# A change to a kernel

A Trainium2 kernel in raw Bass. Each change is traced through the code before it is run; then its result is given, and at the end why.

## The inputs

The reference program's inputs, by name, type and shape:

~~~text
x: float32 [4, 256, 128]
ctx_1024: float32 [4, 512, 128]
mask_BxS2_bk0: bool [4, 512]
mask_BxSxS2_bk1: bool [4, 256, 512]
L0_xattn_Wq: float32 [128, 128]
L0_xattn_bq: float32 [128]
L0_xattn_Wkv: float32 [256, 128]
L0_xattn_bkv: float32 [256]
L0_xattn_qn_w: float32 [8]
L0_xattn_qn_b: float32 [8]
L0_xattn_kn_w: float32 [8]
L0_xattn_kn_b: float32 [8]
L0_xattn_Wo: float32 [128, 128]
L0_xattn_bo: float32 [128]
L0_ffn_Wq: float32 [128, 128]
L0_ffn_bq: float32 [128]
L0_ffn_Wk: float32 [128, 128]
L0_ffn_bk: float32 [128]
L0_ffn_Wv: float32 [128, 128]
L0_ffn_bv: float32 [128]
L0_ffn_Wo: float32 [128, 128]
L0_ffn_bo: float32 [128]
L0_ffn_gW: float32 [128, 8]
L0_ffn_gb: float32 [8]
L0_ffn_W1: float32 [8, 128, 256]
L0_ffn_b1: float32 [8, 256]
L0_ffn_W2: float32 [8, 256, 128]
L0_ffn_b2: float32 [8, 128]
L0_ffn_ln1_g: float32 [128]
L0_ffn_ln1_b: float32 [128]
L0_ffn_ln2_g: float32 [128]
L0_ffn_ln2_b: float32 [128]
L1_xattn_Wq: float32 [128, 16, 8]
L1_xattn_bq: float32 [16, 8]
L1_xattn_Wk: float32 [128, 16, 8]
L1_xattn_bk: float32 [16, 8]
L1_xattn_Wv: float32 [128, 16, 8]
L1_xattn_bv: float32 [16, 8]
L1_xattn_Wo: float32 [16, 8, 128]
L1_xattn_bo: float32 [128]
L1_ffn_w_router: float32 [128, 8]
L1_ffn_b_router: float32 [8]
L1_ffn_w1: float32 [8, 128, 512]
L1_ffn_b1: float32 [8, 512]
L1_ffn_w2: float32 [8, 512, 128]
L1_ffn_b2: float32 [8, 128]
~~~

## The kernel

This version passes the check below. Parts that the changes do not touch are left out, as marked.

~~~python
import concourse.bass as bass
from concourse import mybir
from contextlib import ExitStack
F32 = mybir.dt.float32
BF16 = mybir.dt.bfloat16
U8 = mybir.dt.uint8
U32 = mybir.dt.uint32
ALU = mybir.AluOpType
ACT = mybir.ActivationFunctionType
AX = mybir.AxisListType
P = 128
B, SQ, SK, D = 4, 256, 512, 128
H, DH = 16, 8
TOK = B * SQ
NT = TOK // P
HU = 4
UPB = H // HU
UNITS = B * UPB
QT = SQ // P
E = 8
CH = 512
QPART = (0, 0, 0, 1, 1, 2)
KPART = (0, 1, 2, 0, 1, 0)
K_RUNS = ((0, 3), (3, 2), (5, 1))
ROW_MASK, ROW_MAX = 64, 96
KROWS = ROW_MAX + 1
VW = 32
MASKED = -(2.0 ** 99)
LOWEST = -3.0e38
ONES_PAIR = 1.0019378662109375
MINUS_ONES_PAIR = -1.0058441162109375
ISQ = DH ** -0.5
class Phase:
    def __init__(self, name, nk, sem, qk_norm, mask):
        self.name, self.nk, self.qk_norm, self.mask = name, nk, qk_norm, mask
# ... lines 36 to 46 left out
        self.proj_ready = s("proj_ready")
        self.u_ready = qk_norm and s("u_ready")
        self.cent_ready = qk_norm and s("cent_ready")
        self.sq_ready = qk_norm and s("sq_ready")
        self.var_ready = qk_norm and s("var_ready")
        self.sd_ready = qk_norm and s("sd_ready")
        self.full_ready = s("full_ready")
        self.hi_ready = s("hi_ready")
# ... lines 55 to 58 left out
        self.placed = s("placed")
        self.maskrow_placed = mask != "full" and s("maskrow_placed")
        self.v_ps = s("v_ps")
        self.v_ready = s("v_ready")
        self.v_masked = mask == "key" and s("v_masked")
        self.vcur_ready = s("vcur_ready")
        self.mcur_ready = mask == "full" and s("mcur_ready")
        self.max_ps = s("max_ps")
        self.max_done = s("max_done")
        self.max_half = mask == "full" and s("max_half")
        self.max_col = mask == "full" and s("max_col")
        self.max_row = s("max_row")
        self.max_placed = [s(f"max_placed{r}") for r in range(2)]
        self.st_ps = s("st_ps")
        self.exp_done = s("exp_done")
        self.pv_done = s("pv_done")
        self.o_ready = s("o_ready")
        self.ot_ps = s("ot_ps")
        self.rd_ready = s("rd_ready")
        self.norm_done = s("norm_done")
        self.att_ps = s("att_ps")
        self.att_ready = s("att_ready")
        self.out_ps = s("out_ps")
        self.out_done = s("out_done")
def batches(a, j):
    kind, c = a.jobs[j]
    w = a.kw if kind == "k" else SQ
    return range(c * CH // w, (c + 1) * CH // w), w
def kept_total(a, j):
    return sum(16 * len(batches(a, i)[0]) for i in range(j % 2, j + 1, 2))
def placed_total(a):
    return sum(16 * len(batches(a, j)[0]) * len(K_RUNS if a.jobs[j][0] == "k" else QPART)
               for j in range(len(a.jobs)))
class NormSemaphores:
    def __init__(self, sem):
        self.var_ready = sem("norm_var_ready")
        self.sd_ready = sem("norm_sd_ready")
        self.done = sem("norm_done")
        self.t_ps = sem("norm_t_ps")
        self.t_ready = sem("norm_t_ready")
class Norm:
    def __init__(self, i, halves_before, tiles_before, shared):
        self.i, self.half0, self.tile0 = i, halves_before, tiles_before
        self.var_ready, self.sd_ready, self.done = shared.var_ready, shared.sd_ready, shared.done
        self.t_ps, self.t_ready = shared.t_ps, shared.t_ready
class GateSemaphores:
    def __init__(self, sem):
        self.logit_ps = sem("gate_logit_ps")
        self.shifted = sem("gate_shifted")
        self.gate_exp = sem("gate_exp")
        self.weight_ready = sem("gate_weight_ready")
        self.wt_ps = sem("gate_wt_ps")
        self.wt_ready = sem("gate_wt_ready")
        self.b2_ps = sem("gate_b2_ps")
        self.acc_ready = sem("gate_acc_ready")
class Moe:
    def __init__(self, i, ft, sem, gates, act, topk):
        self.i, self.ft, self.act, self.topk, self.gates = i, ft, act, topk, gates
        s = lambda what: sem(f"moe{i}_{what}")
        self.small_loaded = s("small_loaded")
        self.w_loaded = [s(f"w_loaded{r}") for r in range(2)]
        self.up_ps = s("up_ps")
        self.hid_ready = s("hid_ready")
        self.down_ps = s("down_ps")
        self.down_done = s("down_done")
def build(nc, I, out):
    ctx = ExitStack()
    with ctx:
        sb = lambda name, shape, dt=F32: ctx.enter_context(nc.sbuf_tensor(name, shape, dt))
        sem = lambda name: ctx.enter_context(nc.semaphore(name))
        PS = ctx.enter_context(nc.psum_tensor("PS", [P, 8, CH], F32))
        Kop = sb("Kop", [P, B * H, SK], BF16)
        Qop = sb("Qop", [P, B * H, SQ], BF16)
        Kself = Kop[:].rearrange("p a (c k) -> p (a c) k", k=SQ)[:, 0:B * H, :]
        scratch = sb("scratch", [P, 16 * CH])
        X = sb("X", [P, NT, D])
        XN = sb("XN", [P, NT, D])
        XB = sb("XB", [P, NT, D])
        xT = sb("xT", [P, TOK])
        ctxT = sb("ctxT", [P, B * SK])
        att = sb("att", [P, B, QT, D])
        parts = sb("parts", [P, 2, 3, CH], BF16)
        Vall = sb("Vall", [P, B * H, 4, DH + 1])
        Vcur = sb("Vcur", [P, 2, 4, HU, VW])
        mqk = sb("mqk", [P, B * QT, SK], BF16)
        mkq = sb("mkq", [P, B * 2, 2 * SQ], BF16)
        osb = sb("osb", [P, 2, SQ])
        mcur = sb("mcur", [P, 2, QT, SK], BF16)
        junk = parts[:].rearrange("p r s c -> p (r s) c")
        mstf = sb("mstf", [P, 2, 32])
        gate = sb("gate", [P, 2, 4])
        mst = sb("mst", [P, 2, 32], BF16)
        mtr = sb("mtr", [P, 2, 32], BF16)
        ident = sb("ident", [P, P])
        identb = sb("identb", [P, P], BF16)
        cmat = sb("cmat", [P, P])
# ... lines 155 to 163 left out
        eps6 = sb("eps6", [P, 1])
        rden = sb("rden", [P, 2, QT * HU])
        gl = [sb(f"gl{i}", [P, NT, E]) for i in range(4)]
        g8 = sb("g8", [P, NT, 8])
# ... lines 168 to 174 left out
        W = {}
# ... lines 176 to 191 left out
        maskrow_raw = scratch[0:1, 10 * CH:11 * CH].bitcast(U8)
        mkq_raw = scratch[:, 14 * CH:16 * CH].bitcast(U8).rearrange("p (b c) -> p b c", c=2 * SQ)
        prob = scratch[:].rearrange("p (r c) -> p r c", r=2)
        hid = scratch[:, 0:8 * CH].rearrange("p (r f c) -> p r f c", r=2, f=4)
# ... lines 196 to 207 left out
        A = [Phase("ax", 4, sem, True, "key"), Phase("as", 2, sem, False, None),
             Phase("al", 4, sem, False, "full")]
        A[0].src = A[2].src = ctxT
        A[1].src = xT
        norms = NormSemaphores(sem)
        N = [Norm(i, 2 * (i - (i > 3)), NT * i + (i > 2), norms) for i in range(6)]
        gate_sems = GateSemaphores(sem)
        M = [Moe(0, 2, sem, gate_sems, ACT.Relu, 2), Moe(1, 4, sem, gate_sems, ACT.Gelu, 1)]
# ... lines 216 to 218 left out
        kept_q = nc.dram_tensor("kept_q", (B, 3 * DH, H, SQ), BF16, kind="Internal").ap()
        kept_k = {nk: nc.dram_tensor(f"kept_k{nk}", (B, 3 * DH, H, nk * P), BF16, kind="Internal").ap()
# ... lines 221 to 223 left out
        def _(sp):
            sp.dma_start(X[:], I["x"].rearrange("(t p) d -> p t d", p=P)).then_inc(x_loaded, 16)
            sp.dma_start(maskrow_raw, I["mask0_row"]).then_inc(masks_loaded, 16)
            sp.dma_start(keepraw[:], I["mask0_col"]).then_inc(masks_loaded, 16)
            for n, t in (("ident", ident), ("cmat", cmat), ("gmat", gmat)):
                sp.dma_start(t[:], I[n]).then_inc(const_loaded, 16)
            sp.dma_start(lnw[:], I["lnw"]).then_inc(const_loaded, 16)
# ... lines 231 to 245 left out
            def place_parts(a):
                def place(j):
                    sp.wait_ge(a.kept[j % 2], kept_total(a, j))
                    k = a.jobs[j][0] == "k"
                    op = (Kop if a.nk == 4 else Kself) if k else Qop
                    back = (kept_k[a.nk] if k else kept_q)
                    for b in batches(a, j)[0]:
                        for first, n in (K_RUNS if k else [(t, 1) for t in range(len(QPART))]):
                            part = (KPART if k else QPART)[first]
                            sp.dma_start(op[first * DH:(first + n) * DH, b * H:(b + 1) * H, :],
                                         back[b, part * DH:(part + n) * DH, :, :]).then_inc(a.placed, 16)
# ... lines 257 to 265 left out
                place(len(a.jobs) - 1)
            def place_max(a, u, par, half):
                sp.wait_ge(a.max_row, u + 1)
                for g in range(4):
                    dst = Qop[ROW_MAX:ROW_MAX + 1, bass.ds(u * HU, HU), :].rearrange(
                        "o h (q g j) -> o (h q) g j", q=QT, g=4)[:, :, g, :]
                    sp.dma_start(dst, mtr[32 * g:32 * g + HU * QT, par, :]).then_inc(a.max_placed[par], 16)
            def attention(a):
                if a.mask == "key":
                    sp.wait_ge(pool_rows, B + 1)
                    for half in range(2):
                        sp.dma_start(Kop[ROW_MAX:ROW_MAX + 1, half * 32:(half + 1) * 32, :].rearrange("o a k -> o (a k)").bitcast(F32),
                                     I["minus_ones"]).then_inc(a.maskrow_placed, 16)
                    sp.wait_ge(maskrow_ready, 1)
                    for h in range(H):
                        sp.dma_start(
                            Kop[ROW_MASK:ROW_MASK + 1, :, :].rearrange("o (b h) k -> o b h k", h=H)[:, :, h, :],
                            maskrow.rearrange("o (b k) -> o b k", b=B)).then_inc(a.maskrow_placed, 16)
                place_parts(a)
                place_max(a, 0, 0, 0)
                place_max(a, 1, 1, 0)
                with sp.Fori(1, UNITS // 2) as k:
                    place_max(a, 2 * k, 0, k)
                    place_max(a, 2 * k + 1, 1, k)
            def experts(i, m):
                def load(e, slot, name):
                    w = m.ft * P
                    sp.dma_start(w1s[:, slot, 0:w + m.ft], I[f"w1{i}"][bass.ds(e, 1), :, :].rearrange("e p f -> p (e f)")).then_inc(m.w_loaded[slot], 16)
                    sp.dma_start(w2s[:, slot, 0:w], I[f"w2{i}"][bass.ds(e, 1), :, :].rearrange("e p f -> p (e f)")).then_inc(m.w_loaded[slot], 16)
                load(0, 0, "")
                load(1, 1, "")
                with sp.Fori(1, E // 2) as k:
                    sp.wait_ge(m.down_ps, (2 * k - 1) * NT)
                    load(2 * k, 0, "")
                    sp.wait_ge(m.down_ps, 2 * k * NT)
                    load(2 * k + 1, 1, "")
            attention(A[0])
            sp.wait_ge(A[0].pv_done, UNITS)
            sp.dma_start(mkq_raw, I["mask1_kq"]).then_inc(masks_loaded, 16)
            sp.wait_ge(zerorow_ready, 1)
# ... lines 306 to 309 left out
            attention(A[1])
            sp.wait_ge(A[1].pv_done, UNITS)
            experts(0, M[0])
            sp.wait_ge(M[0].down_ps, E * NT)
            attention(A[2])
            sp.wait_ge(A[2].pv_done, UNITS)
            experts(1, M[1])
            sp.wait_ge(M[1].down_done, E * NT)
            sp.dma_start(out.rearrange("(t p) d -> p t d", p=P), XB[:]).then_inc(stored, 16)
            sp.wait_ge(stored, 16)
        @block.gpsimd
        def _(pool):
            for b in range(B):
                nc.gpsimd.memset(Kop[:, b * H:(b + 1) * H, :].bitcast(F32), 0.0).then_inc(pool_rows, 1)
            nc.gpsimd.memset(Qop[:].bitcast(F32), ONES_PAIR).then_inc(pool_rows, 1)
            nc.gpsimd.memset(Vcur[:], 0.0)
            nc.gpsimd.memset(mst[:], 0.0)
            nc.gpsimd.memset(eps6[:], 1e-6)
            nc.gpsimd.memset(zrow, 0.0).then_inc(zerorow_ready, 1)
            for e in range(E):
                nc.gpsimd.memset(iota[:, e:e + 1], float(e))
            nc.gpsimd.memset(Vall[:], 1.0).then_inc(pool_const, 1)
            pool.wait_ge(masks_loaded, 16 * 3)
            nc.gpsimd.tensor_scalar(mqk[:], mraw, MASKED, None,
                                    ALU.mult).then_inc(mqk_ready, 1)
            def stage(a, u, par, first=False):
                if not first:
                    pool.wait_ge(a.pv_done, u - 1)
                src = Vall[:, bass.ds(u * HU, HU), 0:a.nk, :].rearrange("p h k d -> p k h d")
                last = nc.gpsimd.tensor_copy(Vcur[:, par, 0:a.nk, :, 0:DH + 1], src)
                last.then_inc(a.vcur_ready, 1)
            def stage_mask(a, u, par, first=False):
                if a.mask == "full":
                    if not first:
                        pool.wait_ge(a.max_row, u - 1)
                    nc.gpsimd.tensor_copy(mcur[:, par, :, :], mqk[:, bass.ds(u // UPB * QT, QT), :]).then_inc(a.mcur_ready, 1)
            for a in A:
                if a.mask == "key":
                    pool.wait_ge(a.v_ready, a.vt)
                    pool.wait_ge(dve_const, 1)
                    for t in range(a.vt):
                        b, k = divmod(t, a.nk)
                        v = Vall[:, b * H:(b + 1) * H, k, :]
                        nc.gpsimd.tensor_scalar(v, v, keep[:, t:t + 1], None, ALU.mult).then_inc(a.v_masked, 1)
                    pool.wait_ge(a.v_masked, a.vt)
                else:
                    pool.wait_ge(a.v_ready, a.vt)
                stage_mask(a, 0, 0, True)
                stage_mask(a, 1, 1, True)
                stage(a, 0, 0, True)
                stage(a, 1, 1, True)
                stage_mask(a, 2, 0)
                stage_mask(a, 3, 1)
                with pool.Fori(1, UNITS // 2 - 1) as k:
                    stage(a, 2 * k, 0)
                    stage_mask(a, 2 * k + 2, 0)
                    stage(a, 2 * k + 1, 1)
                    stage_mask(a, 2 * k + 3, 1)
                stage(a, UNITS - 2, 0)
                stage(a, UNITS - 1, 1)
                if a.mask == "key":
                    pool.wait_ge(a.vcur_ready, UNITS)
                    nc.gpsimd.memset(Vall[:], 1.0).then_inc(pool_const, 1)
        @block.scalar
        def _(act):
            def norm_sd(n):
                act.wait_ge(n.var_ready, n.i + 1)
                nc.scalar.activation(sd[:], veps[:], ACT.Sqrt).then_inc(n.sd_ready, 1)
            def norm_transposed(n):
                for half in range(2):
                    act.wait_ge(n.t_ps, n.half0 + half + 1)
                    nc.scalar.copy(xT[:, half * CH:(half + 1) * CH], PS[:, 6 + half, :]).then_inc(n.t_ready, 1)
            def prepare(a):
                nj = len(a.jobs)
                if a.qk_norm:
                    act.wait_ge(pool_const, 1)
                    for j in range(nj):
                        act.wait_ge(a.cent_ready, j + 1)
                        nc.scalar.copy(cbuf[:, j, :], PS[:, j, :])
                        nc.scalar.activation(ubuf[:, j, :], PS[:, j, :], ACT.Square).then_inc(a.sq_ready, 1)
                    for j in range(nj):
                        act.wait_ge(a.var_ready, j + 1)
                        nc.scalar.activation(ubuf[:, j, :], PS[:, j, :], ACT.Sqrt, bias=eps6[:]).then_inc(a.sd_ready, 1)
                for j in range(nj):
                    r = j % 2
                    act.wait_ge(a.full_ready, j + 1)
                    if j >= 2:
                        act.wait_ge(a.kept[r], kept_total(a, j - 2))
                    nc.scalar.copy(parts[:, r, 0, :], ubuf[:, j, :]).then_inc(a.hi_ready, 1)
                    act.wait_ge(a.rest_ready, j + 1)
                    nc.scalar.copy(parts[:, r, 1, :], rbuf[:, r, :]).then_inc(a.mid_ready, 1)
            def exps(a, u, par, first=False):
                if not first:
                    act.wait_ge(a.pv_done, u - 1)
                for s in range(2 * a.nk):
                    act.wait_ge(a.st_ps, u * 2 * a.nk + s + 1)
                    nc.scalar.activation(prob[:, par, s * CH:(s + 1) * CH], PS[:, 4 + s % 2, :],
                                         ACT.Exp).then_inc(a.exp_done, 1)
            def evacuate(a, u, par, first=False):
                act.wait_ge(a.pv_done, u + 1)
                if not first:
                    act.wait_ge(a.ot_ps, u - 1)
                nc.scalar.copy(osb[:, par, :], PS[:, 6, 0:SQ]).then_inc(a.o_ready, 1)
            def attention(i, a):
                exps(a, 0, 0, True)
                exps(a, 1, 1, True)
                evacuate(a, 0, 0, True)
                exps(a, 2, 0)
                evacuate(a, 1, 1, True)
                with act.Fori(1, UNITS // 2 - 1) as k:
                    exps(a, 2 * k + 1, 1)
                    evacuate(a, 2 * k, 0)
                    exps(a, 2 * k + 2, 0)
                    evacuate(a, 2 * k + 1, 1)
                exps(a, UNITS - 1, 1)
                evacuate(a, UNITS - 2, 0)
                evacuate(a, UNITS - 1, 1)
                for half in range(2):
                    act.wait_ge(a.att_ps, half + 1)
                    nc.scalar.mul(xT[:, half * CH:(half + 1) * CH], PS[:, half, :],
                                  ISQ if i == 2 else 1.0).then_inc(a.att_ready, 1)
            def gates(m):
                act.wait_ge(m.gates.shifted, m.i + 1)
                nc.scalar.activation(gl[1][:], gl[0][:], ACT.Exp).then_inc(m.gates.gate_exp, 1)
                act.wait_ge(m.gates.wt_ps, m.i + 1)
                nc.scalar.copy(wT[:].rearrange("e (a c) -> e a c", a=2), PS[0:E, 1:3, :]).then_inc(m.gates.wt_ready, 1)
            def experts(i, m):
                def hidden(e, j, n0):
                    c = j % 2
                    if n0 is not None:
                        act.wait_ge(m.down_ps, n0)
                    for f in range(m.ft):
                        act.wait_ge(m.up_ps, (e * 2 + c) * m.ft + f + 1)
                        bank = (j * m.ft + f) % 4
                        nc.scalar.activation(hid[:, c, f, :], PS[:, bank, :], m.act,
                                             bias=w1s[:, j // 2, m.ft * P + f:m.ft * P + f + 1]).then_inc(m.hid_ready, 1)
                hidden(0, 0, None)
                hidden(0, 1, None)
                hidden(1, 2, 4)
                hidden(1, 3, 8)
                with act.Fori(1, E // 2) as k:
                    for j in range(4):
                        hidden(2 * k + j // 2, j, k * 16 + 4 * (j - 1))
            act.wait_ge(const_loaded, 16 * 8)
            nc.scalar.copy(identb[:], ident[:]).then_inc(identb_ready, 1)
            norm_sd(N[0])
            norm_transposed(N[0])
            prepare(A[0])
            attention(0, A[0])
            norm_sd(N[1])
# ... lines 460 to 476 left out
        def _(dve):
            steps = [0]
            def link(ins):
                steps[0] += 1
                ins.then_inc(dve_step, 1)
                dve.wait_ge(dve_step, steps[0])
            def count(ins):
                steps[0] += 1
                ins.then_inc(dve_step, 1)
            def sync():
                dve.wait_ge(dve_step, steps[0])
            V = nc.vector
            def over_tiles(t):
                return t[:].unsqueeze(1).to_broadcast([P, NT, D])
            def norm(n, src, dst, transposed=True):
                for t in range(NT):
# ... lines 493 to 499 left out
                link(V.reciprocal(rs[:], sd[:]))
                for t in range(NT):
                    V.tensor_scalar(dst[:, t, :], src[:, t, :], mv[:, t, 0:1], rs[:, t:t + 1],
                                    ALU.subtract, ALU.mult).then_inc(n.done, 1)
                dve.wait_ge(n.done, n.tile0 + NT)
            def prepare(i, a):
                nj = len(a.jobs)
                dve.wait_ge(a.w_loaded, 16 * 8)
                for j, (kind, c) in enumerate(a.jobs):
                    dve.wait_ge(a.proj_ready, j + 1)
                    scale = ISQ if (kind == "q" and i == 1) else 1.0
                    ins = V.tensor_scalar(ubuf[:, j, :], PS[:, j, :], W[f"b{kind}{i}"][:], scale,
                                          ALU.add, ALU.mult)
                    ins.then_inc(a.u_ready if a.qk_norm else a.full_ready, 1)
                if a.qk_norm:
                    for j, (kind, c) in enumerate(a.jobs):
                        dve.wait_ge(a.sd_ready, j + 1)
                        link(V.reciprocal(ubuf[:, j, :], ubuf[:, j, :]))
                        link(V.tensor_tensor(cbuf[:, j, :], cbuf[:, j, :], ubuf[:, j, :], ALU.mult))
                        o = 0 if kind == "q" else 2
                        ins = V.tensor_scalar(ubuf[:, j, :], cbuf[:, j, :], lnw[:, o:o + 1],
                                              lnw[:, o + 1:o + 2], ALU.mult, ALU.add)
                        ins.then_inc(a.full_ready, 1)
                        split(a, j)
                else:
                    for j in range(nj):
                        split(a, j)
            def split(a, j):
                r = j % 2
                dve.wait_ge(a.hi_ready, j + 1)
                V.tensor_tensor(rbuf[:, r, :], ubuf[:, j, :], parts[:, r, 0, :],
                                ALU.subtract).then_inc(a.rest_ready, 1)
                dve.wait_ge(a.mid_ready, j + 1)
                V.tensor_tensor(parts[:, r, 2, :], rbuf[:, r, :], parts[:, r, 1, :],
                                ALU.subtract).then_inc(a.parts_ready, 1)
            def values(i, a):
                if i == 0:
                    dve.wait_ge(pool_const, 1)
                if i == 1:
                    dve.wait_ge(pool_const, 2)
                for t in range(a.vt):
                    b, k = divmod(t, a.nk)
                    if t % 4 == 0:
                        dve.wait_ge(a.v_ps, t // 4 + 1)
                    V.tensor_tensor(Vall[:, b * H:(b + 1) * H, k, 0:DH],
                                    PS[:, 6 + t // 4 % 2, t % 4 * D:(t % 4 + 1) * D].rearrange("p (h d) -> p h d", d=DH),
                                    W[f"bv{i}"][:].rearrange("p (h d) -> p h d", d=DH), ALU.add).then_inc(a.v_ready, 1)
            def maxima(a, u, par, first=False):
                if not first:
                    dve.wait_ge(a.max_row, u - 1)
                if a.mask == "full":
                    dve.wait_ge(a.mcur_ready, u + 1)
                    dve.wait_ge(mqk_ready, 1)
                    for s in range(2 * a.nk):
                        if s % 2 == 0:
                            dve.wait_ge(a.max_ps, u * 2 * a.nk + s + 2)
                            V.memset(gate[:, par, s // 2:s // 2 + 1], 0.0)
                        V.tensor_tensor_reduce(out=junk[:, s % 4, :], in0=PS[:, s % 4, :], in1=mcur[:, par, s % 2, :],
                                               scale=1.0, scalar=LOWEST, op0=ALU.add, op1=ALU.max,
                                               accum_out=mstf[:, par, s:s + 1]).then_inc(
                                                   a.max_done if s % 2 else a.max_half, 1)
                    dve.wait_ge(a.max_done, (u + 1) * a.nk)
                    V.tensor_copy(mst[:, par, 0:2 * a.nk], mstf[:, par, 0:2 * a.nk]).then_inc(a.max_col, 1)
                    dve.wait_ge(a.max_col, u + 1)
                else:
                    for p in range(a.nk):
                        dve.wait_ge(a.max_ps, u * 2 * a.nk + 2 * p + 2)
                        banks = PS[:, p % 2 * 2:p % 2 * 2 + 2, :]
                        if a.nk == 4:
                            V.tensor_reduce(mst[:, par, 2 * p:2 * p + 2], banks, AX.X, ALU.max).then_inc(a.max_done, 1)
                        else:
                            V.tensor_reduce(mst[:, par, 4 * p:4 * p + 4].rearrange("p (i q) -> p q i", q=2),
                                            banks.rearrange("p q (i k) -> p q i k", i=2), AX.X,
                                            ALU.max).then_inc(a.max_done, 1)
                    dve.wait_ge(a.max_done, (u + 1) * a.nk)
                if not first:
                    dve.wait_ge(a.max_placed[par], (u - par) * 32)
                V.transpose(mtr[:, par, :], mst[:, par, :]).then_inc(a.max_row, 1)
            def normalise(a, u, par, first=False):
                dve.wait_ge(a.ot_ps, u + 1)
                o = PS[:, 7, :].rearrange("p (r q h c) -> p r q h c", r=2, q=QT, h=HU)[:, 0]
                rd = rden[:, par, :].rearrange("p (q h) -> p q h", q=QT)
                V.reciprocal(rd, o[:, :, :, DH]).then_inc(a.rd_ready, 1)
                dve.wait_ge(a.rd_ready, u + 1)
                dst = att[:, bass.ds(u // UPB, 1), :, bass.ds(u % UPB * HU * DH, HU * DH)].rearrange(
                    "p b q (h d) -> p (b q) h d", h=HU)
                V.tensor_tensor(dst, o[:, :, :, 0:DH],
                                rd.unsqueeze(3).to_broadcast([P, QT, HU, DH]), ALU.mult).then_inc(a.norm_done, 1)
            def attention(i, a):
                maxima(a, 0, 0, True)
                maxima(a, 1, 1, True)
                maxima(a, 2, 0)
                maxima(a, 3, 1)
                maxima(a, 4, 0)
                if i == 0:
                    dve.wait_ge(mqk_ready, 1)
                normalise(a, 0, 0)
                with dve.Fori(1, UNITS // 2 - 2) as k:
                    maxima(a, 2 * k + 3, 1)
                    normalise(a, 2 * k - 1, 1)
                    maxima(a, 2 * k + 4, 0)
                    normalise(a, 2 * k, 0)
                maxima(a, UNITS - 1, 1)
                for u in range(UNITS - 5, UNITS):
                    normalise(a, u, u % 2)
            def project_out(i, a, res, dst):
                for t in range(NT):
                    dve.wait_ge(a.out_ps, t // 4 + 1)
                    V.tensor_tensor(dst[:, t, :], PS[:, 2 + t // 4, t % 4 * D:(t % 4 + 1) * D], res[:, t, :],
                                    ALU.add).then_inc(a.out_done, 1)
                dve.wait_ge(a.out_done, NT)
            def gates(i, m, res):
                g0, g1, g2, g3 = (g[:] for g in gl)
                dve.wait_ge(m.small_loaded, 16 * 3)
                dve.wait_ge(m.gates.logit_ps, m.i + 1)
                gb = gateB[i][:].unsqueeze(1).to_broadcast([P, NT, E])
                link(V.tensor_tensor(g2, PS[:, 0, 0:NT * E].rearrange("p (t e) -> p t e", e=E), gb, ALU.add))
                link(V.tensor_reduce(gs[:], g2, AX.X, ALU.max))
                per = gs[:].unsqueeze(2).to_broadcast([P, NT, E])
                V.tensor_tensor(g0, g2, per, ALU.subtract).then_inc(m.gates.shifted, 1)
                dve.wait_ge(m.gates.gate_exp, m.i + 1)
                link(V.tensor_reduce(gs[:], g1, AX.X, ALU.add))
                link(V.reciprocal(rs[:], gs[:]))
                link(V.tensor_tensor(g2, g1, rs[:].unsqueeze(2).to_broadcast([P, NT, E]), ALU.mult))
                for t in range(NT):
                    count(V.max(g8[:, t, :], gl[2][:, t, :]))
                sync()
                for t in range(NT):
                    count(V.max_index(gi[:, t, :], g8[:, t, :], gl[2][:, t, :]))
                sync()
                link(V.tensor_copy(gif[:], gi[:]))
                io = iota[:].unsqueeze(1).to_broadcast([P, NT, E])
                pick = lambda k: gif[:, :, k:k + 1].to_broadcast([P, NT, E])
                if m.topk == 1:
                    V.tensor_tensor(gw_[:], io, pick(0), ALU.is_equal).then_inc(m.gates.weight_ready, 1)
                else:
                    link(V.tensor_tensor(g3, io, pick(0), ALU.is_equal))
                    link(V.tensor_tensor(g0, io, pick(1), ALU.is_equal))
                    link(V.tensor_tensor(g3, g3, g0, ALU.add))
                    V.tensor_tensor(gw_[:], g3, g2, ALU.mult).then_inc(m.gates.weight_ready, 1)
                dve.wait_ge(m.gates.weight_ready, m.i + 1)
                dve.wait_ge(m.gates.b2_ps, m.i + 1)
                V.tensor_tensor(XB[:], PS[:, 3:5, :].rearrange("p a (t d) -> p (a t) d", d=D), res[:],
                                ALU.add).then_inc(m.gates.acc_ready, 1)
                dve.wait_ge(m.gates.acc_ready, m.i + 1)
            def experts(i, m):
                def add(e, first=False):
                    for t in range(NT):
                        n = e * NT + t
                        dve.wait_ge(m.down_ps, n + 1)
                        if not first:
                            dve.wait_ge(m.down_done, n + 1 - NT)
                        V.scalar_tensor_tensor(XB[:, t, :], PS[:, 4 + t % 4, 0:D],
                                               gw_[:, t, bass.ds(e, 1)], XB[:, t, :],
                                               ALU.mult, ALU.add).then_inc(m.down_done, 1)
                add(0, True)
                with dve.Fori(1, E) as e:
                    add(e)
                dve.wait_ge(m.down_done, E * NT)
# ... lines 659 to 700 left out
            experts(1, M[1])
        @block.tensor
        def _(pe):
            mm = nc.tensor.matmul
            def norm_transpose(n, extra=0):
                pe.wait_ge(const_loaded, 16 * 8)
                for half in range(2):
                    pe.wait_ge(n.done, n.tile0 + 4 * half + 4)
                    if extra:
                        pe.wait_ge(n.done, n.tile0 + NT + extra)
                    for t in range(4 * half, 4 * half + 4):
                        last = nc.tensor.transpose(PS[:, 6 + half, t % 4 * P:(t % 4 + 1) * P], XN[:, t, :], ident[:])
                    last.then_inc(n.t_ps, 1)
            def prepare(i, a, n):
                pe.wait_ge(a.w_loaded, 16 * 8)
                pe.wait_ge(ctx_loaded, 16)
                for j, (kind, c) in enumerate(a.jobs):
                    src = xT if kind == "q" else a.src
                    if j == 0 or src is xT:
                        pe.wait_ge(n.t_ready, n.half0 + 2)
                    mm(PS[:, j, :], W[f"{kind}{i}"][:], src[:, c * CH:(c + 1) * CH], start=True, stop=True).then_inc(a.proj_ready, 1)
                if a.qk_norm:
                    for j in range(len(a.jobs)):
                        pe.wait_ge(a.u_ready, j + 1)
                        mm(PS[:, j, :], cmat[:], ubuf[:, j, :], start=True, stop=True).then_inc(a.cent_ready, 1)
                    for j in range(len(a.jobs)):
                        pe.wait_ge(a.sq_ready, j + 1)
                        mm(PS[:, j, :], gmat[:], ubuf[:, j, :], start=True, stop=True).then_inc(a.var_ready, 1)
                for t in range(a.vt):
                    if t % 4 == 0 and t >= 8:
                        pe.wait_ge(a.v_ready, t - 4)
                    last = mm(PS[:, 6 + t // 4 % 2, t % 4 * D:(t % 4 + 1) * D], a.src[:, t * P:(t + 1) * P],
                              W[f"v{i}"][:], start=True, stop=True)
                    if t % 4 == 3:
                        last.then_inc(a.v_ps, 1)
            def max_slot(a, u, s, first=False):
                n = u * 2 * a.nk + s
                if s % 2 == 0 and not (first and s < 4):
                    pe.wait_ge(a.max_done, u * a.nk + s // 2 - 1)
                bank = s % 4
                hp, q = divmod(s, 2)
                if a.nk == 4:
                    last = mm(PS[:, bank, :], unit_head(Qop, u, hp, ROW_MAX, q * P, P),
                              unit_head(Kop, u, hp, ROW_MAX, 0, SK), start=True, stop=True)
                else:
                    for i in range(2):
                        last = mm(PS[:, bank, i * SQ:(i + 1) * SQ], unit_head(Qop, u, 2 * hp + i, ROW_MAX, q * P, P),
                                  unit_head(Kself, u, 2 * hp + i, ROW_MAX, 0, SQ), start=True, stop=True)
                last.then_inc(a.max_ps, 1)
            def unit_head(op, u, h, rows, first, n):
                return op[0:rows, bass.ds(u * HU + h, 1), first:first + n].rearrange("p o c -> p (o c)")
            def score_slot(a, u, s, first=False):
                n = u * 2 * a.nk + s
                if not (first and s < 2):
                    pe.wait_ge(a.exp_done, n - 1)
                bank = 4 + s % 2
                h, kt0 = divmod(2 * s, a.nk)
                K = Kop if a.nk == 4 else Kself
                if a.mask == "full":
                    mm(PS[:, bank, :], identb[:], mkq[:, bass.ds(u // UPB * 2 + s % 2, 1), :].rearrange("p o k -> p (o k)"),
                       start=True, stop=False, skip_group_check=True)
                for kk in range(2):
                    last = mm(PS[:, bank, kk * SQ:(kk + 1) * SQ],
                              unit_head(K, u, h, KROWS, (kt0 + kk) * P, P), unit_head(Qop, u, h, KROWS, 0, SQ),
                              start=a.mask != "full", stop=True, skip_group_check=True)
                last.then_inc(a.st_ps, 1)
            def value_tile(a, u, par, kt):
                for h in range(HU):
                    last = mm(PS[32 * h:32 * h + 32, 6, 0:SQ], Vcur[:, par, kt, h, :],
                              prob[:, par, (h * a.nk + kt) * SQ:(h * a.nk + kt + 1) * SQ],
                              start=kt == 0, stop=kt == a.nk - 1)
                if kt == a.nk - 1:
                    last.then_inc(a.pv_done, 1)
            def to_tokens(a, u, par, first=False):
                pe.wait_ge(a.o_ready, u + 1)
                if not first:
                    pe.wait_ge(a.norm_done, u)
                for q in range(QT):
                    last = nc.tensor.transpose(PS[:, 7, q * P:(q + 1) * P], osb[:, par, q * P:(q + 1) * P], ident[:])
                last.then_inc(a.ot_ps, 1)
            def step(a, u, par, half, maxes=True, scores=True, values=True, tokens=True, first=False, ftok=False):
                if scores:
                    pe.wait_ge(a.max_placed[par], half * 64 + 64)
                for i in range(a.nk):
                    if tokens and i == a.nk // 2:
                        to_tokens(a, u - 2, par, ftok)
                    for s in (2 * i, 2 * i + 1):
                        if maxes:
                            max_slot(a, u + 2, s)
                        if scores:
                            score_slot(a, u, s, first)
                    if values:
                        if i == 0:
                            pe.wait_ge(a.exp_done, u * 2 * a.nk)
                            pe.wait_ge(a.vcur_ready, u)
                            if not first_values(u):
                                pe.wait_ge(a.o_ready, u - 1)
                        value_tile(a, u - 1, 1 - par, i)
            def first_values(u):
                return isinstance(u, int) and u == 1
            def attention(i, a):
                pe.wait_ge(a.placed, placed_total(a))
                if i < 2:
                    pe.wait_ge(a.maskrow_placed, 16 * (H + 2 * (i == 0)))
                pe.wait_ge(a.v_ready, a.vt)
                if i == 1:
                    pe.wait_ge(mkq_ready, 1)
                for u in range(2):
                    for s in range(2 * a.nk):
                        max_slot(a, u, s, first=u == 0)
                step(a, 0, 0, 0, values=False, tokens=False, first=True)
                step(a, 1, 1, 0, tokens=False)
                step(a, 2, 0, 1, ftok=True)
                with pe.Fori(1, UNITS // 2 - 2) as k:
                    step(a, 2 * k + 1, 1, k)
                    step(a, 2 * k + 2, 0, k + 1)
                step(a, UNITS - 3, 1, UNITS // 2 - 2)
                step(a, UNITS - 2, 0, UNITS // 2 - 1, maxes=False)
                step(a, UNITS - 1, 1, UNITS // 2 - 1, maxes=False)
                step(a, UNITS, 0, 0, maxes=False, scores=False)
                to_tokens(a, UNITS - 1, 1)
                pe.wait_ge(a.norm_done, UNITS)
                for half in range(2):
                    for t in range(4 * half, 4 * half + 4):
                        last = nc.tensor.transpose(PS[:, half, t % 4 * P:(t % 4 + 1) * P], att[:, t // QT, t % QT, :], ident[:])
                    last.then_inc(a.att_ps, 1)
                for t in range(NT):
                    if t % 4 == 0:
                        pe.wait_ge(a.att_ready, t // 4 + 1)
                    last = mm(PS[:, 2 + t // 4, t % 4 * D:(t % 4 + 1) * D], xT[:, t * P:(t + 1) * P], W[f"o{i}"][:],
                       start=True, stop=True)
                    if t % 4 == 3:
                        last.then_inc(a.out_ps, 1)
            def gates(i, m, n):
                pe.wait_ge(m.small_loaded, 16 * 3)
                pe.wait_ge(n.t_ready, n.half0 + 2)
                for t in range(NT):
                    last = mm(PS[:, 0, t * E:(t + 1) * E], xT[:, t * P:(t + 1) * P], gateW[i][:], start=True, stop=True)
                last.then_inc(m.gates.logit_ps, 1)
                pe.wait_ge(m.gates.weight_ready, m.i + 1)
                for t in range(NT):
                    last = nc.tensor.transpose(PS[0:E, 1 + t // 4, t % 4 * P:(t % 4 + 1) * P], gw_[:, t, :], ident[:])
                last.then_inc(m.gates.wt_ps, 1)
                pe.wait_ge(m.gates.wt_ready, m.i + 1)
                for t in range(NT):
                    last = mm(PS[:, 3 + t // 4, t % 4 * D:(t % 4 + 1) * D], wT[:, t * P:(t + 1) * P], b2s[i][:], start=True, stop=True)
                last.then_inc(m.gates.b2_ps, 1)
                pe.wait_ge(m.gates.acc_ready, m.i + 1)
            def experts(i, m):
                def up(e, j, first=False):
                    c = j % 2
                    if c == 0:
                        pe.wait_ge(m.w_loaded[j // 2], (e - j // 2) * 16 + 32)
                    for f in range(m.ft):
                        n = (e * 2 + c) * m.ft + f
                        if not (first and c * m.ft + f < 4):
                            pe.wait_ge(m.hid_ready, n - 3)
                        mm(PS[:, (j * m.ft + f) % 4, :], w1s[:, j // 2, f * P:(f + 1) * P],
                           xT[:, c * CH:(c + 1) * CH], start=True, stop=True).then_inc(m.up_ps, 1)
                def down(e, j, first=False):
                    c = j % 2
                    pe.wait_ge(m.hid_ready, (e * 2 + c + 1) * m.ft)
                    for t in range(4):
                        n = e * NT + 4 * c + t
                        if not (first and c == 0):
                            pe.wait_ge(m.down_done, n - 3)
                        for f in range(m.ft):
                            last = mm(PS[:, 4 + t, 0:D], hid[:, c, f, t * P:(t + 1) * P],
                                      w2s[:, j // 2, f * D:(f + 1) * D], start=f == 0, stop=f == m.ft - 1)
                        last.then_inc(m.down_ps, 1)
                up(0, 0, True)
                up(0, 1, True)
# ... lines 873 to 876 left out
                down(1, 2)
                with pe.Fori(1, E // 2) as k:
                    up(2 * k, 0)
                    down(2 * k - 1, 3)
# ... lines 881 to 903 left out
def kernel(**inputs):
    import numpy as np
    import concourse.bacc as bacc
    from concourse.bass_utils import run_bass_kernel_spmd
    g = {k: np.asarray(v) for k, v in inputs.items()}
# ... lines 909 to 918 left out
    def up(w, b, ft):
        return rows(np.concatenate([w, b.reshape(E, ft, P).transpose(0, 2, 1)], 2))
    def down(w, ft):
        return rows(w.reshape(E, ft, P, D).transpose(0, 2, 1, 3).reshape(E, P, ft * D))
    a = {
        "x": rows(g["x"].reshape(TOK, D)),
        "ctxT": rows(g["ctx_1024"].reshape(B * SK, D).T),
        "mask0_row": rows(m0.reshape(1, B * SK)),
        "mask0_col": rows(m0.reshape(B * SK // P, P).T),
        "mask1_qk": rows(m1.reshape(B * QT, P, SK).transpose(1, 0, 2)),
        "mask1_kq": rows(m1.reshape(B, SQ, SK // P, P).transpose(3, 0, 2, 1).reshape(P, B * 2, 2 * SQ)),
        "minus_ones": np.full((1, B * H * SK // 4), MINUS_ONES_PAIR, np.float32),
        "ident": np.eye(P, dtype=np.float32), "cmat": centre, "gmat": mean,
        "lnw": rows(np.stack([heads(g[x0 + n]) for n in ("qn_w", "qn_b", "kn_w", "kn_b")], 1)),
        "wq0": by_dim(g[x0 + "Wq"].T), "wk0": by_dim(Wkv[:D].T), "wv0": rows(Wkv[D:].T), "wo0": rows(g[x0 + "Wo"].T),
# ... lines 934 to 944 left out
    }
    nc = bacc.Bacc("TRN2", target_bir_lowering=False, num_devices=1, dynamic_dma_scratch_size=1024)
    aps = {n: nc.dram_tensor("in_" + n, v.shape, mybir.dt.from_np(v.dtype), kind="ExternalInput").ap()
           for n, v in a.items()}
    out = nc.dram_tensor("out", (TOK, D), F32, kind="ExternalOutput").ap()
    build(nc, aps, out)
    r = run_bass_kernel_spmd(nc, [{"in_" + n: v for n, v in a.items()}], core_ids=[0])
    return r.results[0]["out"].reshape(B, SQ, D)
~~~

## The check

Each version is built for the chip and then run in the instruction-level simulator with its race detector on. The run must end, and the outputs must be finite and agree with the reference within bounds. A version can fail by a data race, a semaphore race, a deadlock, NaN or inf, wrong values, a read of memory that it has not written, or a refusal by the build. The simulator fills memory that was never written with NaN and refuses most reads of bytes that still belong to an earlier tile. The race detector takes semaphore waits and drains, with what follows from them, as order. Queue order serves between TensorE's matmuls and transposes, except in the row-tile case below; on another engine it does not order a compute instruction's write after an earlier compute instruction's read, whatever the distance. It also counts as data races, when nothing orders them, two engines on one PSUM bank and 32-partition quadrant, reads included; two matmuls from different row tiles of one tiling mode into one bank and quadrant; and two Pool instructions in which different Q7 cores both read or both write the same 16 partitions, the cores being counted from each operand's start partition. A wait on an engine's compute instruction covers its earlier compute instructions. Most reads of SBUF or PSUM bytes last written under another tensor's name are refused, padding included.

## Change 1, to the kernel above

~~~diff
--- before.py
+++ after.py
@@ -360,11 +360,15 @@
                 stage(a, 1, 1, True)
                 stage_mask(a, 2, 0)
                 stage_mask(a, 3, 1)
-                with pool.Fori(1, UNITS // 2 - 1) as k:
+                stage_mask(a, 4, 0)
+                with pool.Fori(1, UNITS // 2 - 2) as k:
                     stage(a, 2 * k, 0)
-                    stage_mask(a, 2 * k + 2, 0)
+                    stage_mask(a, 2 * k + 3, 1)
                     stage(a, 2 * k + 1, 1)
-                    stage_mask(a, 2 * k + 3, 1)
+                    stage_mask(a, 2 * k + 4, 0)
+                stage(a, UNITS - 4, 0)
+                stage_mask(a, UNITS - 1, 1)
+                stage(a, UNITS - 3, 1)
                 stage(a, UNITS - 2, 0)
                 stage(a, UNITS - 1, 1)
                 if a.mask == "key":
@@ -409,7 +413,7 @@
                 act.wait_ge(a.pv_done, u + 1)
                 if not first:
                     act.wait_ge(a.ot_ps, u - 1)
-                nc.scalar.copy(osb[:, par, :], PS[:, 6, 0:SQ]).then_inc(a.o_ready, 1)
+                nc.scalar.copy(osb[:, par, :], PS[:, 6, par * SQ:(par + 1) * SQ]).then_inc(a.o_ready, 1)
             def attention(i, a):
                 exps(a, 0, 0, True)
                 exps(a, 1, 1, True)
@@ -577,7 +581,7 @@
                 V.transpose(mtr[:, par, :], mst[:, par, :]).then_inc(a.max_row, 1)
             def normalise(a, u, par, first=False):
                 dve.wait_ge(a.ot_ps, u + 1)
-                o = PS[:, 7, :].rearrange("p (r q h c) -> p r q h c", r=2, q=QT, h=HU)[:, 0]
+                o = PS[:, 7, :].rearrange("p (r q h c) -> p r q h c", r=2, q=QT, h=HU)[:, par]
                 rd = rden[:, par, :].rearrange("p (q h) -> p q h", q=QT)
                 V.reciprocal(rd, o[:, :, :, DH]).then_inc(a.rd_ready, 1)
                 dve.wait_ge(a.rd_ready, u + 1)
@@ -766,7 +770,7 @@
                 last.then_inc(a.st_ps, 1)
             def value_tile(a, u, par, kt):
                 for h in range(HU):
-                    last = mm(PS[32 * h:32 * h + 32, 6, 0:SQ], Vcur[:, par, kt, h, :],
+                    last = mm(PS[32 * h:32 * h + 32, 6, par * SQ:(par + 1) * SQ], Vcur[:, par, kt, h, :],
                               prob[:, par, (h * a.nk + kt) * SQ:(h * a.nk + kt + 1) * SQ],
                               start=kt == 0, stop=kt == a.nk - 1)
                 if kt == a.nk - 1:
@@ -774,9 +778,9 @@
             def to_tokens(a, u, par, first=False):
                 pe.wait_ge(a.o_ready, u + 1)
                 if not first:
-                    pe.wait_ge(a.norm_done, u)
+                    pe.wait_ge(a.norm_done, u - 1)
                 for q in range(QT):
-                    last = nc.tensor.transpose(PS[:, 7, q * P:(q + 1) * P], osb[:, par, q * P:(q + 1) * P], ident[:])
+                    last = nc.tensor.transpose(PS[:, 7, (par * QT + q) * P:(par * QT + q + 1) * P], osb[:, par, q * P:(q + 1) * P], ident[:])
                 last.then_inc(a.ot_ps, 1)
             def step(a, u, par, half, maxes=True, scores=True, values=True, tokens=True, first=False, ftok=False):
                 if scores:
@@ -794,10 +798,10 @@
                             pe.wait_ge(a.exp_done, u * 2 * a.nk)
                             pe.wait_ge(a.vcur_ready, u)
                             if not first_values(u):
-                                pe.wait_ge(a.o_ready, u - 1)
+                                pe.wait_ge(a.o_ready, u - 2)
                         value_tile(a, u - 1, 1 - par, i)
             def first_values(u):
-                return isinstance(u, int) and u == 1
+                return isinstance(u, int) and u <= 2
             def attention(i, a):
                 pe.wait_ge(a.placed, placed_total(a))
                 if i < 2:
@@ -811,7 +815,9 @@
                 step(a, 0, 0, 0, values=False, tokens=False, first=True)
                 step(a, 1, 1, 0, tokens=False)
                 step(a, 2, 0, 1, ftok=True)
-                with pe.Fori(1, UNITS // 2 - 2) as k:
+                step(a, 3, 1, 1, ftok=True)
+                step(a, 4, 0, 2)
+                with pe.Fori(2, UNITS // 2 - 2) as k:
                     step(a, 2 * k + 1, 1, k)
                     step(a, 2 * k + 2, 0, k + 1)
                 step(a, UNITS - 3, 1, UNITS // 2 - 2)
~~~

### Trace

1. The diff, hunk by hunk.
   - Pool: `stage_mask(a, 4, 0)` is hoisted, the loop runs k=1..5, and a tail holds units 12 to 15. Touches mcur, Vcur, mcur_ready, vcur_ready.
   - ACT `evacuate`: reads bank 6 columns `par * SQ` onward.
   - DVE `normalise`: reads bank 7 at `[:, par]`.
   - PE `value_tile`: writes bank 6, half par.
   - PE `to_tokens`: writes bank 7, half par; wait becomes `norm_done, u - 1`.
   - PE `step`: wait becomes `o_ready, u - 2`.
   - `first_values`: `u <= 2`.
   - PE `attention`: steps 3 and 4 are peeled, step 3 with `ftok=True`; the loop starts at k=2.

2. Pool counts. UNITS = 4*4 = 16, so `Fori(1, UNITS // 2 - 2)` gives k=1..5. Masks: 0,1,2,3,4, then 5,6 (k=1) through 13,14 (k=5), then 15. Stages: 0,1, then 2,3 through 10,11, then 12,13,14,15. Each unit appears once and in order for both semaphores. Parities agree: 2k+3 is odd with slot 1, 2k+4 is even with slot 0.

3. Can the earlier mask staging stall Pool for ever? `stage_mask(a, 4, 0)` waits `max_row >= 3`, the end of maxima(2). That needs mcur_ready 3, already given, and the max slots of unit 2, issued in PE step 0, which has no values. At k=1, `stage_mask(5)` waits `max_row >= 4`, which needs unit 3's slots from step 1. Step 1 needs `vcur_ready >= 1`, given by stage(0). At the tail, `stage_mask(15)` waits 14, maxima(13), whose slots come from step 11; that needs vcur_ready 11, and stage(12) has brought it to 13. No cycle. The mcur slot is also free: mask u waits for maxima(u-2), its last reader.

4. Shapes. Bank 7 has 512 fp32 columns, viewed as r=2, q=2, h=4, c=32. Half r starts at r*256, q adds 128. `to_tokens` writes `(par * QT + q) * P`, which is 0/128 or 256/384. They agree. Bank 6 halves are 0:256 and 256:512, each matmul staying inside one bank. The reads and writes are of fp32, legal for ACT, DVE and PE.

5. Accumulation flags. `start=kt == 0` on one half clears the has_written bits of the whole bank in that quadrant. Unit u-2's group is complete before unit u-1's first matmul, since PE issues them in sequence. Only bits are cleared and not data, so the finished half survives.

6. Reuse of the same half. value_tile(u-1) overwrites the half last held by unit u-3. `o_ready >= u - 2` means units 0..u-3 are evacuated. With u=2, value_tile(1) writes half 1 for the first time in this attention, so byte overlap is absent there. The bytes are protected; the bank as a whole is a separate matter.

7. Can PE write bank 6 while ACT reads it? Take A[0], nk=4, step(2). Before its first value matmul, PE waits `max_placed[0]`, the max slots' max_done, the score slots' exp_done, then:
   `pe.wait_ge(a.exp_done, u * 2 * a.nk)`, value 16;
   `pe.wait_ge(a.vcur_ready, u)`, value 2;
   and `first_values(2)` is now true, so there is no o_ready wait.
   It then writes `PS[32 * h:32 * h + 32, 6, 256:512]` for h=0..3, all four quadrants.
   ACT's order is exps(0), exps(1), evacuate(0), exps(2). evacuate(0) waits `pv_done >= 1`, met at the end of step 1, and reads `PS[:, 6, 0:SQ]` over 128 partitions, all four quadrants of bank 6.

8. Does some other wait order that pair? exp_done 16 is the last exp of unit 1, just ahead of evacuate(0) on ACT, so it does not cover the copy. Score slots s=0 and s=1 of unit 2 wait 15 and 16, no further. The first wait above that is slot s=2 at i=1: n-1 = 16+2-1 = 17, the first exp of unit 2, which follows evacuate(0). So kt=1 onward is covered, but kt=0 is issued earlier, at i=0. `to_tokens(0)` waits `o_ready >= 1`, but only at i=2.

9. Other engines as carriers: Pool's stage(0) and stage(1), giving vcur_ready 2, wait on nothing from ACT in this phase. max_placed and max_done come from DVE and SP; maxima(2) and maxima(3) wait on max_ps, max_row and max_placed, none of which follows evacuate(0). In the other direction, evacuate(0) waits only pv_done 1, before value_tile(1). The pair is unordered. The Trainium skill's page on PSUM says two engines in one bank and quadrant collide even at disjoint columns, with reads included.

10. Middle trip, step(9) of A[0]: the wait is o_ready 7, evacuations 0..6. evacuate(7) follows exps(8), which exp_done 72 closes; the first exp of unit 9 comes after it and is waited for only at s=2. value_tile(8), kt=0, is again free against evacuate(7). The last, step(16), waits o_ready 14; with no scores, evacuate(14) is open against value_tile(15) until to_tokens(14) waits 15.

11. Bank 7, same question. In step(3), `ftok=True` drops the norm_done wait, so to_tokens(1) writes columns 256:512 while normalise(0) may read 0:256. DVE runs maxima(4), then normalise(0). Before i=2 the max slots of unit 5 wait at most `max_done` 5*4+0 = 20, which maxima(4) reaches before normalise(0). Nothing closes it. Later to_tokens(u) waits u-1, leaving normalise(u-1) open. Here PE and DVE share all four quadrants.

12. Weighing. Pool's reordering, the loop bounds, the shapes and the accumulation bits hold. The relaxed waits protect bytes by half but not banks. The first pair met is value_tile(1), kt=0, against evacuate(0) in bank 6 during the first attention, missing an order on every schedule; bank 7 follows in step 3. Neither produces a hang or an unwritten read. The forecast is a data race reported as a PSUM bank conflict.

Verdict before the run: it fails with a data race (chance of passing: 3 in 100).

### Result

The version failed with a data race.

~~~text
PsumBankConflict: PSUM bank conflict (core 0): PE WRITE(PS) and the earlier Activation READ(PS) both use PSUM bank 6, partitions 0-31, and nothing orders them: the earlier instruction is Activation instruction #51 and engine PE is only synchronized with Activation instructions through #50.
Prior Instruction I-973 : ACT TensorCopy wait:S[ax_pv_done]>=1 out=[dt.float32@osb_set:[[512, 128], [1, 256]]] in=[dt.float32@PS_set+3072:[[4096, 128], [1, 256]]]  update:S[ax_o_ready]++1
Current Instruction I-3375 :  PE Matmult wait:S[ax_vcur_ready]>=2 out=[dt.float32@PS_set+3328:[[4096, 32], [1, 256]]] in=[dt.float32@scratch_set+4096:[[8192, 128], [1, 256]], dt.float32@Vcur_set+512:[[1024, 128], [1, 32]]] start_tensor_calc=True stop_tensor_calc=False tile_size=(128, 32) tile_position=(0, 0) 
~~~

## Why change 1 failed

Another version passed the same check. Against the failing version (the hunks that bear on the fault; 3 others are left out):

~~~diff
--- before.py
+++ after.py
@@ -413,7 +413,7 @@
                 act.wait_ge(a.pv_done, u + 1)
                 if not first:
                     act.wait_ge(a.ot_ps, u - 1)
-                nc.scalar.copy(osb[:, par, :], PS[:, 6, par * SQ:(par + 1) * SQ]).then_inc(a.o_ready, 1)
+                nc.scalar.copy(osb[:, par, :], PS[:, 6, 0:SQ]).then_inc(a.o_ready, 1)
             def attention(i, a):
                 exps(a, 0, 0, True)
                 exps(a, 1, 1, True)
@@ -581,7 +585,7 @@
                 V.transpose(mtr[:, par, :], mst[:, par, :]).then_inc(a.max_row, 1)
             def normalise(a, u, par, first=False):
                 dve.wait_ge(a.ot_ps, u + 1)
-                o = PS[:, 7, :].rearrange("p (r q h c) -> p r q h c", r=2, q=QT, h=HU)[:, par]
+                o = PS[:, 7, :].rearrange("p (r q h c) -> p r q h c", r=2, q=QT, h=HU)[:, 0]
                 rd = rden[:, par, :].rearrange("p (q h) -> p q h", q=QT)
                 V.reciprocal(rd, o[:, :, :, DH]).then_inc(a.rd_ready, 1)
                 dve.wait_ge(a.rd_ready, u + 1)
@@ -770,7 +771,7 @@
                 last.then_inc(a.st_ps, 1)
             def value_tile(a, u, par, kt):
                 for h in range(HU):
-                    last = mm(PS[32 * h:32 * h + 32, 6, par * SQ:(par + 1) * SQ], Vcur[:, par, kt, h, :],
+                    last = mm(PS[32 * h:32 * h + 32, 6, 0:SQ], Vcur[:, par, kt, h, :],
                               prob[:, par, (h * a.nk + kt) * SQ:(h * a.nk + kt + 1) * SQ],
                               start=kt == 0, stop=kt == a.nk - 1)
                 if kt == a.nk - 1:
@@ -778,9 +779,9 @@
             def to_tokens(a, u, par, first=False):
                 pe.wait_ge(a.o_ready, u + 1)
                 if not first:
-                    pe.wait_ge(a.norm_done, u - 1)
+                    pe.wait_ge(a.norm_done, u)
                 for q in range(QT):
-                    last = nc.tensor.transpose(PS[:, 7, (par * QT + q) * P:(par * QT + q + 1) * P], osb[:, par, q * P:(q + 1) * P], ident[:])
+                    last = nc.tensor.transpose(PS[:, 7, q * P:(q + 1) * P], osb[:, par, q * P:(q + 1) * P], ident[:])
                 last.then_inc(a.ot_ps, 1)
             def step(a, u, par, half, maxes=True, scores=True, values=True, tokens=True, first=False, ftok=False):
                 if scores:
@@ -798,10 +799,10 @@
                             pe.wait_ge(a.exp_done, u * 2 * a.nk)
                             pe.wait_ge(a.vcur_ready, u)
                             if not first_values(u):
-                                pe.wait_ge(a.o_ready, u - 2)
+                                pe.wait_ge(a.o_ready, u - 1)
                         value_tile(a, u - 1, 1 - par, i)
             def first_values(u):
-                return isinstance(u, int) and u <= 2
+                return isinstance(u, int) and u == 1
             def attention(i, a):
                 pe.wait_ge(a.placed, placed_total(a))
                 if i < 2:
@@ -815,9 +816,7 @@
                 step(a, 0, 0, 0, values=False, tokens=False, first=True)
                 step(a, 1, 1, 0, tokens=False)
                 step(a, 2, 0, 1, ftok=True)
-                step(a, 3, 1, 1, ftok=True)
-                step(a, 4, 0, 2)
-                with pe.Fori(2, UNITS // 2 - 2) as k:
+                with pe.Fori(1, UNITS // 2 - 2) as k:
                     step(a, 2 * k + 1, 1, k)
                     step(a, 2 * k + 2, 0, k + 1)
                 step(a, UNITS - 3, 1, UNITS // 2 - 2)
~~~

The rule is on the Trainium skill's PSUM page and in the check: two engines may not use one PSUM bank and 32-partition quadrant unordered, whatever the columns.

The change puts alternate units in alternate halves of bank 6 and relaxes the reuse wait to `pe.wait_ge(a.o_ready, u - 2)`, with `u <= 2` in `first_values`. That covers the bytes but not the bank.

In `step(a, 2, 0, 1, ftok=True)` no `o_ready` wait precedes the kt=0 `value_tile` of unit 1; the first, in `to_tokens`, comes at i=2. I-3375 writes `PS_set+3328`, which is 6*512+256. I-973, `evacuate` of unit 0, reads `PS_set+3072`, which is 6*512. PE's `exp_done` wait of 16 reaches only unit 1's last exp, just before that copy on ACT. This fits "#51" and "through #50". The first covering `exp_done` wait, 17, comes after the kt=0 matmuls.

The repair restores `u - 1` and `u == 1`, so step 2 waits for `o_ready` 1. Those two lines cure the fault. Returning the columns to `0:SQ` only removes the halves.

A chip would be exposed too. The page measures `PSUM_COLLISION` and wrong read data for overlapping accesses at disjoint columns. The copy is next on ACT once `exp_done` reaches 16, so overlap is possible (not run).

The trace in hindsight. The forecast was right, and by the real cause. Step 8 decided it: unit 2's first two score slots wait for `exp_done` 15 and 16, and 17 comes only at s=2, after kt=0. The message's "#50" against "#51" agrees.

The result settles the bank 6 doubt of steps 6 and 7. Bank 7, in step 11, was not reported (not run), but its count holds: unit 5's slots before `to_tokens` ask for at most `max_done` 20. The passing version lacks that fault: step 3 is back in the loop with `ftok` False, and `pe.wait_ge(a.norm_done, u)` orders the earlier `normalise`.

To carry over. When a change splits a PSUM bank into halves and loosens the reuse wait by one unit, check order per bank and quadrant against the other engine's access to the other half, counting which increment each remaining wait reaches.
